# Front stage: order of the last tile's head evacuation on ScalarE and VectorE, and an earlier scale-down near the end of the tile loop

A Trainium2 kernel in raw Bass, reviewed for correctness before it was run.

## The reference

~~~python
import numpy as np
import jax
import jax.numpy as jnp
def _softmax(x, axis=-1):
    return jax.nn.softmax(x, axis=axis)
def _gelu(x):
    return jax.nn.gelu(x, approximate=True)
def _silu(x):
    return jax.nn.silu(x)
def _sigmoid(x):
    return jax.nn.sigmoid(x)
def _layernorm(x, axis=-1, eps=1e-05):
    m = jnp.mean(x, axis=axis, keepdims=True)
    v = jnp.var(x, axis=axis, keepdims=True)
    return (x - m) / jnp.sqrt(v + eps)
def _scatter_add(tgt, idx, src, axis=0):
    return tgt.at[idx].add(src)
def _segment_sum(src, seg, n):
    return jax.ops.segment_sum(src, seg, n)
kernel_name = 'mk_gnn_resnorm_d4_gnn_r8_872fdf'
def setup_inputs(seed: int=0):
    np.random.seed(seed)
    _w = jnp.asarray
    def _rec_inputs():
        import jax
        import jax.numpy as jnp
        _gk = jax.random.key(seed)
        x = -7.329e-05 + 0.9999 * jax.random.normal(jax.random.fold_in(_gk, 1), (1250, 1024), jnp.float32)
        _s = jax.random.randint(jax.random.fold_in(_gk, 2), (10000,), 0, 1250, jnp.int32)
        _d = jax.random.randint(jax.random.fold_in(_gk, 3), (10000,), 0, 1250, jnp.int32)
        _loop = jnp.arange(1250, dtype=jnp.int32)
        src = jnp.concatenate([_s, _d, _loop])
        dst = jnp.concatenate([_d, _s, _loop])
        _o = jnp.argsort(dst, stable=True)
        src = src[_o]
        dst = dst[_o]
        edge_weight = -0.000130211 + 0.031236 * jax.random.normal(jax.random.fold_in(_gk, 13), (21250,), jnp.float32)
        return (x, src, dst, edge_weight)
    x, src, dst, edge_weight = _rec_inputs()
    def _L0_gnn_setup():
        import jax, jax.numpy as jnp
        import numpy as np
        INDIM = 1024
        OUTDIM = 1024
        NNZ = 8192
        N = 6250
        key = jax.random.key(seed)
        k1, k2, k3, k4, k5 = jax.random.split(key, 5)
        x = jax.random.normal(k1, (N, INDIM), dtype=jnp.float32)
        stdv = np.sqrt(6.0 / (INDIM + OUTDIM))
        nnz_weight = jax.random.uniform(k2, (NNZ,), dtype=jnp.float32, minval=-stdv, maxval=stdv)
        bias = jax.random.normal(k3, (OUTDIM,), dtype=jnp.float32) * 0.02
        row = jax.random.randint(k4, (NNZ,), 0, OUTDIM, dtype=jnp.int64)
        col = jax.random.randint(k5, (NNZ,), 0, INDIM, dtype=jnp.int64)
        edge_index = jnp.stack([row, col])
        return {'x': x, 'nnz_weight': nnz_weight, 'bias': bias, 'edge_index': edge_index}
    _L0_gnn_all = _L0_gnn_setup()
    _L0_gnn_in = {k: v for k, v in _L0_gnn_all.items() if k in ('bias',)}
    del _L0_gnn_all
    def _L1_gnn_setup():
        import jax, jax.numpy as jnp
        import numpy as np
        N = 2500
        E = 40000
        IN = 1024
        HID = 256
        H = 4
        D = HID // H
        OUT = 1024
        EPS = 1e-06
        NEG_SLOPE = 0.2
        key = jax.random.key(seed)
        ks = jax.random.split(key, 8)
        x = jax.random.normal(ks[0], (N, IN), dtype=jnp.float32)
        edge_index = jax.random.randint(ks[1], (2, E), 0, N, dtype=jnp.int64)
        s = 0.02
        return {'x': x, 'edge_index': edge_index, 'rms_w': jnp.ones((IN,), dtype=jnp.float32), 'W_down': jax.random.normal(ks[2], (IN, HID), dtype=jnp.float32) * s, 'Wl': jax.random.normal(ks[3], (HID, HID), dtype=jnp.float32) * s, 'Wr': jax.random.normal(ks[4], (HID, HID), dtype=jnp.float32) * s, 'att': jax.random.normal(ks[5], (H, D), dtype=jnp.float32) * s, 'W_up': jax.random.normal(ks[6], (HID, OUT), dtype=jnp.float32) * s}
    _L1_gnn_all = _L1_gnn_setup()
    _L1_gnn_in = {k: v for k, v in _L1_gnn_all.items() if k in ('rms_w', 'W_down', 'Wl', 'Wr', 'att', 'W_up')}
    del _L1_gnn_all
    def _L2_gnn_setup():
        import jax, jax.numpy as jnp
        import numpy as np
        N_NODES = 1250
        N_EDGES = 20000
        DIM = 1024
        key = jax.random.key(seed)
        k1, k2, k3 = jax.random.split(key, 3)
        x = jax.random.normal(k1, (N_NODES, DIM), dtype=jnp.float32)
        edge_index = jax.random.randint(k2, (2, N_EDGES), 0, N_NODES, dtype=jnp.int64)
        W = jax.random.normal(k3, (DIM, DIM), dtype=jnp.float32) * (1.0 / np.sqrt(DIM))
        b = jnp.zeros((DIM,), dtype=jnp.float32)
        return {'x': x, 'edge_index': edge_index, 'W': W, 'b': b}
    _L2_gnn_all = _L2_gnn_setup()
    _L2_gnn_in = {k: v for k, v in _L2_gnn_all.items() if k in ('W', 'b')}
    del _L2_gnn_all
    def _L3_gnn_setup():
        import jax, jax.numpy as jnp
        import numpy as np
        N_NODES = 3125
        N_EDGES = 50000
        D = 1024
        def _sage_layer(h, edge_src, edge_dst, deg_inv, W_self, W_neigh, b):
            msg = h[edge_src]
            agg = jax.ops.segment_sum(msg, edge_dst, num_segments=h.shape[0])
            mean = agg * deg_inv[:, None]
            return h @ W_self + mean @ W_neigh + b
        key = jax.random.key(seed)
        ks = jax.random.split(key, 8)
        s = 1.0 / np.sqrt(D)
        return {'x': jax.random.normal(ks[0], (N_NODES, D), dtype=jnp.float32), 'edge_src': jax.random.randint(ks[1], (N_EDGES,), 0, N_NODES, dtype=jnp.int32), 'edge_dst': jax.random.randint(ks[2], (N_EDGES,), 0, N_NODES, dtype=jnp.int32), 'W_self0': jax.random.normal(ks[3], (D, D), dtype=jnp.float32) * s, 'W_neigh0': jax.random.normal(ks[4], (D, D), dtype=jnp.float32) * s, 'b0': jnp.zeros((D,), dtype=jnp.float32), 'W_self1': jax.random.normal(ks[5], (D, D), dtype=jnp.float32) * s, 'W_neigh1': jax.random.normal(ks[6], (D, D), dtype=jnp.float32) * s, 'b1': jnp.zeros((D,), dtype=jnp.float32)}
    _L3_gnn_all = _L3_gnn_setup()
    _L3_gnn_in = {k: v for k, v in _L3_gnn_all.items() if k in ('W_self0', 'W_neigh0', 'b0', 'W_self1', 'W_neigh1', 'b1')}
    del _L3_gnn_all
    return {'x': x, 'src': src, 'dst': dst, 'edge_weight': edge_weight, 'L0_gnn_bias': _L0_gnn_in['bias'], 'L1_gnn_rms_w': _L1_gnn_in['rms_w'], 'L1_gnn_W_down': _L1_gnn_in['W_down'], 'L1_gnn_Wl': _L1_gnn_in['Wl'], 'L1_gnn_Wr': _L1_gnn_in['Wr'], 'L1_gnn_att': _L1_gnn_in['att'], 'L1_gnn_W_up': _L1_gnn_in['W_up'], 'L2_gnn_W': _L2_gnn_in['W'], 'L2_gnn_b': _L2_gnn_in['b'], 'L3_gnn_W_self0': _L3_gnn_in['W_self0'], 'L3_gnn_W_neigh0': _L3_gnn_in['W_neigh0'], 'L3_gnn_b0': _L3_gnn_in['b0'], 'L3_gnn_W_self1': _L3_gnn_in['W_self1'], 'L3_gnn_W_neigh1': _L3_gnn_in['W_neigh1'], 'L3_gnn_b1': _L3_gnn_in['b1']}
def reference(x, src, dst, edge_weight, L0_gnn_bias, L1_gnn_rms_w, L1_gnn_W_down, L1_gnn_Wl, L1_gnn_Wr, L1_gnn_att, L1_gnn_W_up, L2_gnn_W, L2_gnn_b, L3_gnn_W_self0, L3_gnn_W_neigh0, L3_gnn_b0, L3_gnn_W_self1, L3_gnn_W_neigh1, L3_gnn_b1):
    import jax
    import jax.numpy as jnp
    def _L0_gnn_ref(x, nnz_weight, bias, edge_index):
        import jax, jax.numpy as jnp
        import numpy as np
        INDIM = 1024
        OUTDIM = 1024
        NNZ = 8192
        N = 6250
        row, col = (edge_index[0], edge_index[1])
        W = jnp.zeros((OUTDIM, INDIM), dtype=nnz_weight.dtype).at[row, col].add(nnz_weight)
        return x @ W.T + bias
    def _L1_gnn_ref(x, edge_index, rms_w, W_down, Wl, Wr, att, W_up):
        import jax, jax.numpy as jnp
        import numpy as np
        N = 2500
        E = 40000
        IN = 1024
        HID = 256
        H = 4
        D = HID // H
        OUT = 1024
        EPS = 1e-06
        NEG_SLOPE = 0.2
        n = x.shape[0]
        ms = jnp.mean(jnp.square(x), axis=-1, keepdims=True)
        x = x * jax.lax.rsqrt(ms + EPS) * rms_w
        x = x @ W_down
        loop = jnp.arange(n, dtype=edge_index.dtype)
        src = jnp.concatenate([edge_index[0], loop])
        dst = jnp.concatenate([edge_index[1], loop])
        xl = (x @ Wl).reshape(n, H, D)
        xr = (x @ Wr).reshape(n, H, D)
        msg = xl[src] + xr[dst]
        act = jnp.where(msg > 0, msg, NEG_SLOPE * msg)
        e = jnp.einsum('ehd,hd->eh', act, att)
        m = jax.ops.segment_max(e, dst, num_segments=n)
        p = jnp.exp(e - m[dst])
        denom = jax.ops.segment_sum(p, dst, num_segments=n)
        alpha = p / (denom[dst] + 1e-16)
        out = jax.ops.segment_sum(alpha[..., None] * xl[src], dst, num_segments=n)
        out = out.reshape(n, HID)
        return out @ W_up
    def _L2_gnn_ref(x, edge_index, W, b):
        import jax, jax.numpy as jnp
        import numpy as np
        N_NODES = 1250
        N_EDGES = 20000
        DIM = 1024
        n = x.shape[0]
        loops = jnp.arange(n, dtype=edge_index.dtype)
        src = jnp.concatenate([edge_index[0], loops])
        dst = jnp.concatenate([edge_index[1], loops])
        deg = jax.ops.segment_sum(jnp.ones_like(dst, dtype=x.dtype), dst, num_segments=n)
        dinv = jnp.where(deg > 0, jax.lax.rsqrt(deg), jnp.zeros_like(deg))
        norm = dinv[src] * dinv[dst]
        h = x @ W
        msg = h[src] * norm[:, None]
        out = jax.ops.segment_sum(msg, dst, num_segments=n) + b
        return jax.nn.relu(out)
    def _L3_gnn_ref(x, edge_src, edge_dst, W_self0, W_neigh0, b0, W_self1, W_neigh1, b1):
        import jax, jax.numpy as jnp
        import numpy as np
        N_NODES = 3125
        N_EDGES = 50000
        D = 1024
        def _sage_layer(h, edge_src, edge_dst, deg_inv, W_self, W_neigh, b):
            msg = h[edge_src]
            agg = jax.ops.segment_sum(msg, edge_dst, num_segments=h.shape[0])
            mean = agg * deg_inv[:, None]
            return h @ W_self + mean @ W_neigh + b
        N = x.shape[0]
        deg = jax.ops.segment_sum(jnp.ones_like(edge_dst, dtype=x.dtype), edge_dst, num_segments=N)
        deg_inv = 1.0 / jnp.maximum(deg, 1.0)
        h = jax.nn.relu(_sage_layer(x, edge_src, edge_dst, deg_inv, W_self0, W_neigh0, b0))
        out = _sage_layer(h, edge_src, edge_dst, deg_inv, W_self1, W_neigh1, b1)
        return out
    edge_index = jnp.stack([src, dst])
    x = _layernorm(x + _L0_gnn_ref(x, edge_weight, L0_gnn_bias, edge_index), axis=-1)
    x = _layernorm(x + _L1_gnn_ref(x, edge_index, L1_gnn_rms_w, L1_gnn_W_down, L1_gnn_Wl, L1_gnn_Wr, L1_gnn_att, L1_gnn_W_up), axis=-1)
    x = _layernorm(x + _L2_gnn_ref(x, edge_index, L2_gnn_W, L2_gnn_b), axis=-1)
    x = _layernorm(x + _L3_gnn_ref(x, src, dst, L3_gnn_W_self0, L3_gnn_W_neigh0, L3_gnn_b0, L3_gnn_W_self1, L3_gnn_W_neigh1, L3_gnn_b1), axis=-1)
    return x
_drawn_inputs = setup_inputs
def setup_inputs(seed=0):
    import zlib
    import numpy as np
    out = dict(_drawn_inputs(seed))
    spreads = {'L1_gnn_rms_w': (1.0, 0.6),
     'L2_gnn_b': (0.0, 0.1),
     'L3_gnn_b0': (0.0, 0.1),
     'L3_gnn_b1': (0.0, 0.1)}
    factors = {'L1_gnn_W_down': 3.25,
     'L1_gnn_Wl': 3.272,
     'L1_gnn_Wr': 8.0,
     'L1_gnn_att': 8.0,
     'L1_gnn_W_up': 3.268}
    for name, (base, spread) in spreads.items():
        noise = np.random.default_rng([zlib.crc32(name.encode()), seed]).standard_normal(out[name].shape)
        drawn = base * np.exp(spread * noise) if base else spread * noise
        out[name] = jnp.asarray(drawn.astype(out[name].dtype))
    for name, factor in factors.items():
        out[name] = (out[name] * factor).astype(out[name].dtype)
    return out
~~~

## The kernel before

This version passed the check below.

Parts that the change does not touch are left out, as marked.

~~~python
from contextlib import ExitStack
import concourse.bass as bass
from concourse import mybir
DT = mybir.dt
F32, F32R, I32 = DT.float32, DT.float32r, DT.int32
ALU = mybir.AluOpType
ACT = mybir.ActivationFunctionType
AX = mybir.AxisListType
P = 128
NODES, EDGES = 1250, 21250
FEAT, HID, HEADS = 1024, 256, 4
HEAD_DIM = HID // HEADS
BLOCKS = -(-NODES // P)
ROWS = BLOCKS * P
KB = FEAT // P
HALF = 512
PAIR = 2 * P
SUB = 63
SUBS = -(-NODES // SUB)
SUB_TILES = 10
WINDOW = SUB_TILES * P
GROUP = 32
ROW_GROUPS = 6
ROW_EDGES = GROUP * ROW_GROUPS
ROUNDS = -(-P * ROW_EDGES // WINDOW)
EDGES_HELD = (ROUNDS + 1) * WINDOW + P * ROW_EDGES
CELL = 11
CELL_VIEW = 2 * P
CELL_COLS = CELL * BLOCKS
BATCH = 4
BATCHES = -(-NODES // (CELL * BATCH))
CELLS = BATCH * BATCHES
WEIGHT_BATCHES = -(-FEAT // (CELL * BATCH))
CELL_ROUNDS = -(-P * ROW_EDGES // CELL_VIEW)
FIELDS = 3
KH = HID // P
FAR_EDGE = 32768.0
NO_NODE = 4 * ROWS
FAR = 1000.0
EPS = 1e-5
RMS_EPS = 1e-6
SLOPE = 0.2
BOUND = 40.0
BIG = 2.0 ** 100
class Memory:
    def __init__(self, nc, ctx, stage):
        self.nc, self.ctx, self.stage, self.named, self.gathered = nc, ctx, stage, [], []
    def sb(self, name, shape, dtype=F32, side=None):
        return self.ctx.enter_context(self.nc.sbuf_tensor(f"{self.stage}_{name}", shape, dtype, side=side))
    def ps(self, name, shape):
        return self.ctx.enter_context(self.nc.psum_tensor(f"{self.stage}_{name}", shape, F32))
    def sem(self, name):
        self.named.append(self.ctx.enter_context(self.nc.semaphore(f"{self.stage}_{name}")))
# ... lines 54 to 68 left out
def setup(nc, io, g, edge_fields):
    with ExitStack() as ctx:
# ... lines 71 to 124 left out
        def _(act):
            act.wait_ge(one_ready, 1)
            for part in range(2):
                nc.scalar.activation(g["counts_t"][:, part * BLOCKS // 2:(part + 1) * BLOCKS // 2, :],
                                     g["one"][:, :].unsqueeze(2).to_broadcast([P, BLOCKS // 2, ROWS]), ACT.Copy,
                                     scale=0.0)
            for part in range(2):
                clear_weights(nc, g, part)
        @block.vector
        def _(dve):
# ... lines 135 to 187 left out
            nc.vector.tensor_scalar(g["cell_row"][:, :], cell_first[:, :], 1.0 / GROUP, None, ALU.mult)\
                .then_inc(row_made, 1)
            nc.vector.tensor_tensor(cell_span[:, :], most[1][:, :], cell_first[:, :], ALU.subtract)\
                .then_inc(most_ready, 1)
            nc.vector.tensor_reduce(found[2][:, 0:2 * SUBS], sub_hit[:, :, :, :].rearrange("p t s g -> p (t s) g"),
# ... lines 193 to 202 left out
            nc.vector.tensor_scalar(g["node"][:, :], g["node"][:, :], lower[:, :], None, ALU.add)
            nc.vector.tensor_tensor(g["part_sign"][:, 1:2], below[:, 2:3], g["part_sign"][:, 0:1], ALU.subtract)
            nc.vector.scalar_tensor_tensor(out=below[:, 0:1], in0=lower[:, :], scalar=FAR, in1=row[:, :],
                                           op0=ALU.mult, op1=ALU.add)
# ... lines 207 to 231 left out
            nc.vector.tensor_tensor(edge_limits[:, SUBS:], edge_limits[:, SUBS:], edge_limits[:, 0:SUBS],
                                    ALU.subtract)
            nc.vector.tensor_copy(g["edge_first"][:, :], edge_limits[:, 0:SUBS])
            dve.drain()
# ... lines 236 to 258 left out
def clear_weights(nc, g, part):
    span = slice(part * WEIGHT_BATCHES // 2, (part + 1) * WEIGHT_BATCHES // 2)
    return nc.scalar.activation(g["weights_held"][0:CELL_COLS, span, :],
                                g["one"][0:CELL_COLS, :].unsqueeze(2)
                                .to_broadcast([CELL_COLS, WEIGHT_BATCHES // 2, BATCH * P]), ACT.Copy, scale=0.0)
def load_table(nc, g, function):
    nc.scalar.activation(g["table_loaded"][:, :], g["one"][:, :], function)
def build_graph(nc, g, edge_fields, wt_d, w_hi, w_lo, xt_first, xt_d):
    COUNT_LAG, FILL = 1, 8
# ... lines 268 to 271 left out
    with nc.Fori(0, rounds), ExitStack() as ctx:
# ... lines 273 to 333 left out
        def _(dve):
            nc.vector.memset(ones[:, :].bitcast(F32), 1.0)
            nc.vector.tensor_scalar(src_high[:, :], fields[:, :, 1], 7, None, ALU.logical_shift_right)
            nc.vector.tensor_scalar(key, fields[:, :, 0], g["cell_base"][0:CELLS, :], float(BLOCKS),
                                    ALU.subtract, ALU.mult)
            dve.drain()
            nc.vector.tensor_scalar(fields[:, :, 1], fields[:, :, 1], P - 1, None, ALU.bitwise_and)
# ... lines 341 to 391 left out
        def _(act):
            load_table(nc, g, ACT.Copy)
            act.wait_ge(weight_turned, 2)
            nc.scalar.activation(edge_weight[:, :, :].rearrange("p g t -> p t g"),
                                 turn_ps[1][:, 0:2 * CELLS].rearrange("p (t g) -> p t g", t=2), ACT.Copy)\
                .then_inc(weight_kept, 1)
            act.wait_ge(weight_kept, 1)
            def weigh_hot(b):
# ... lines 400 to 403 left out
                for t in range(2 * BATCH):
                    last = nc.scalar.activation(src_weight[s][:, t, :], src_hot[s][:, t, :].bitcast(F32), ACT.Copy,
                                                scale=edge_weight[:, b * BATCH + t // 2, t % 2:t % 2 + 1])
                last.then_inc(weighted_ready, 1)
            def split_weights(k):
                act.wait_ge(raw_ready[k], 16)
                nc.scalar.activation(w_hi[:, k, :], w_lo[:, k, :].bitcast(F32), ACT.Copy)
            for b in range(BATCHES):
                if b < WEIGHT_BATCHES:
# ... lines 413 to 480 left out
class WeightSplit:
# ... lines 482 to 496 left out
    def high(self, act, nc, blocks=None):
        for k in blocks or range(self.blocks):
            act.wait_ge(self.raw_ready[k % self.slots], 16 * (k // self.slots + 1))
            scale = 1.0 if self.scale is None else self.scale[:, k:k + 1]
            nc.scalar.activation(self.hi[:, k, :], self.raw[:, k % self.slots, :], ACT.Copy, scale=scale)\
                .then_inc(self.hi_ready, 1)
    def low(self, dve, nc):
        for k in range(self.blocks):
            dve.wait_ge(self.hi_ready, k + 1)
            scale = 1.0 if self.scale is None else self.scale[:, k:k + 1]
            nc.vector.scalar_tensor_tensor(out=self.lo[:, k, :], in0=self.raw[:, k % self.slots, :], scalar=scale,
                                           in1=self.hi[:, k, :].bitcast(F32), op0=ALU.mult,
                                           op1=ALU.subtract).then_inc(self.raw_free, 1)
    def wait(self, pe, k):
        pe.wait_ge(self.raw_free, k + 1)
# ... lines 512 to 521 left out
class Norm:
# ... lines 523 to 531 left out
    def program(self, dve, nc, out, x, n):
# ... lines 533 to 538 left out
        dve.drain()
        return nc.vector.tensor_scalar(out, x, self.mean_var[:, 0:1], self.rstd[:, :], ALU.subtract,
                                       ALU.mult)
def front_stage(nc, g, io, w_hi, w_lo, xt_first, x1_d, xl_d, xr_d, loop_d, best, summed, first_src, dst_wide):
    EARLY, CLEAR, LAST_FILL = BLOCKS - 3, 4, 48
    LAST_ROW = (BLOCKS - 1) * P
    with ExitStack() as ctx:
# ... lines 546 to 561 left out
        xl = m.sb("xl", [P, 2, HID])
        xr = [m.sb(f"xr_{part}", [P, 2, HID], F32R) for part in ("hi", "lo")]
        att_row = m.sb("att_row", [P, HID])
        loop_sum = m.sb("loop_sum", [P, HID])
# ... lines 566 to 573 left out
        xl_ps = m.ps("xl_ps", [P, HID])
        xr_ps = m.ps("xr_ps", [P, HID])
        names = "rms_ready bias_ready w_lo_ready xt_hi_ready xt_lo_ready multiplied y_ps_free bias_added normed turned " \
                "squared yt_hi_ready yt_lo_ready down_whole down_ready down_turned dt_hi_ready dt_lo_ready " \
                "xl_whole xl_ready xr_hi_ready xr_lo_ready xr_ready xr_whole att_ready best_clear first_loaded last_scored"
        s = {n: m.sem(n) for n in names.split()}
        x_ready, xt_ready, y_stored = m.sems("x_ready"), m.sems("xt_ready"), m.sems("y_stored")
# ... lines 581 to 606 left out
        def _(sp):
# ... lines 608 to 622 left out
            def store_heads(tile):
                u = tile % 2
                sp.wait_ge(s["xl_ready"], tile + 1)
                sp.dma_start(rows(xl_d, tile), xl[:, u, :]).then_inc(xl_stored[u], 16)
                sp.wait_ge(s["xr_lo_ready"], tile + 1)
                for d, part in zip(xr_d, xr):
                    sp.dma_start(rows(d, tile), part[:, u, :].bitcast(F32)).then_inc(xr_stored[u], 16)
                sp.wait_ge(s["xr_whole"], tile + 1)
# ... lines 631 to 672 left out
        def _(pe):
            def multiply(tile, half):
                u = tile % 2
                passes = [(part, k) for part in range(3) for k in range(KB)]
                for n in range(half * len(passes) // 2, (half + 1) * len(passes) // 2):
                    part, k = passes[n]
                    if n == 0:
                        pe.wait_ge(s["xt_hi_ready"], tile + 1)
                        pe.wait_ge(s["y_ps_free"], tile)
                    if part == 1 and k == 0:
                        pe.wait_ge(s["xt_lo_ready"], tile + 1)
                    if part == 2 and tile == 0:
                        pe.wait_ge(s["w_lo_ready"], k + 1)
                    held, weight = ((xt_hi, w_hi), (xt_lo, w_hi), (xt_hi, w_lo))[part]
                    for a in range(0, FEAT, HALF):
                        last = nc.tensor.matmul(y_ps[:, a:a + HALF], held[u][:, k, :], weight[:, k, a:a + HALF],
                                                start=(n == 0), stop=(n == len(passes) - 1))
                if half == 1:
                    last.then_inc(s["multiplied"], 1)
            def turn(tile):
                pe.wait_ge(s["normed"], tile + 1)
                if tile >= 1:
                    pe.wait_ge(s["yt_lo_ready"], tile)
                for k in range(KB):
                    last = nc.tensor.transpose(yt_ps[:, k * P:(k + 1) * P], y[:, tile % 2, k * P:(k + 1) * P],
                                               g["ident"][:, :])
                last.then_inc(s["turned"], 1)
            def multiply_turned(tile):
                pe.wait_ge(s["yt_lo_ready"], tile + 1)
                pe.wait_ge(s["down_ready"], tile)
                product(nc, down_ps, yt_hi, yt_lo, w, width=HID).then_inc(s["down_whole"], 1)
            def turn_down(tile):
                pe.wait_ge(s["down_ready"], tile + 1)
                pe.wait_ge(s["dt_lo_ready"], tile)
                for k in range(KH):
                    last = nc.tensor.transpose(dt_ps[:, k * P:(k + 1) * P], down[:, k * P:(k + 1) * P],
                                               g["ident"][:, :])
                last.then_inc(s["down_turned"], 1)
            def multiply_down(tile):
                pe.wait_ge(s["dt_lo_ready"], tile + 1)
                pe.wait_ge(s["xr_ready"], tile)
                product(nc, xl_ps, dt_hi, dt_lo, left, width=HID)
                product(nc, xr_ps, dt_hi, dt_lo, right, width=HID).then_inc(s["xl_whole"], 1)
            for tile in range(BLOCKS + 2):
                if tile < BLOCKS:
                    multiply(tile, 0)
                if tile >= 2:
                    turn_down(tile - 2)
                if 1 <= tile <= BLOCKS:
                    turn(tile - 1)
                if tile < BLOCKS:
                    multiply(tile, 1)
                if tile >= 2:
                    multiply_down(tile - 2)
                if 1 <= tile <= BLOCKS:
                    multiply_turned(tile - 1)
            pe.wait_ge(s["y_ps_free"], BLOCKS)
            for _ in range(LAST_FILL):
                nc.tensor.matmul(y_ps[:, 0:PAIR], g["mask"][:, :],
                                 g["att_wide"][:, :, :].rearrange("p k e -> p (k e)"), start=True, stop=True)
        @block.scalar
        def _(act):
            def split_x(tile):
                u = tile % 2
                if tile >= 1:
                    act.wait_ge(xt_ready[u], 16 * ((tile + 1) // 2 if u else tile // 2))
                if tile >= 2:
                    act.wait_ge(s["multiplied"], tile - 1)
                nc.scalar.activation(xt_hi[u][:, :, :], xt[u][:, :, :], ACT.Copy)\
                    .then_inc(s["xt_hi_ready"], 1)
            def square_sum(tile):
                u = tile % 2
                act.wait_ge(s["normed"], tile + 1)
                if tile >= 2:
                    act.wait_ge(s["down_ready"], tile - 1)
                nc.scalar.activation(square[:, :], y[:, u, :], ACT.Square, accum_out=rms[:, u, 0:1])
                act.drain()
                nc.scalar.activation(rms[:, u, 1:2], rms[:, u, 0:1], ACT.Sqrt, scale=1.0 / FEAT,
                                     bias=g["rms_eps"][:, :]).then_inc(s["squared"], 1)
            def take_turned(tile):
                act.wait_ge(s["turned"], tile + 1)
                if tile >= 1:
                    act.wait_ge(s["down_whole"], tile)
                nc.scalar.activation(yt_hi[:, :, :].rearrange("p b n -> p (b n)"), yt_ps[:, :], ACT.Copy)\
                    .then_inc(s["yt_hi_ready"], 1)
            def take_down(tile):
                act.wait_ge(s["down_turned"], tile + 1)
                if tile >= 1:
                    act.wait_ge(s["xl_whole"], tile)
                nc.scalar.activation(dt_hi[:, :, :].rearrange("p b n -> p (b n)"), dt_ps[:, :], ACT.Copy)\
                    .then_inc(s["dt_hi_ready"], 1)
            def take_heads(tile):
                u = tile % 2
                act.wait_ge(s["xl_whole"], tile + 1)
                if tile >= 2:
                    act.wait_ge(xr_stored[u], 48 * (tile // 2))
                nc.scalar.activation(xr[0][:, u, :], xr_ps[:, :], ACT.Copy).then_inc(s["xr_hi_ready"], 1)
                if tile >= 2:
                    act.wait_ge(xl_stored[u], 16 * (tile // 2))
                nc.scalar.activation(xl[:, u, :], xl_ps[:, :], ACT.Copy).then_inc(s["xl_ready"], 1)
            split_x(0)
            load_table(nc, g, ACT.Sqrt)
            split_x(1)
            for tile in range(BLOCKS + 2):
                if tile >= 2:
                    take_heads(tile - 2)
                if tile < BLOCKS:
                    norm.root(act, nc, g, tile + 1)
                    square_sum(tile)
                if tile == 0:
                    act.wait_ge(s["rms_ready"], 16)
                    for split in (w, left, right):
                        split.high(act, nc)
                if tile == 0:
                    take_turned(0)
                if tile + 2 < BLOCKS:
                    split_x(tile + 2)
                if 1 <= tile <= BLOCKS:
                    take_down(tile - 1)
                if 1 <= tile < BLOCKS:
                    take_turned(tile)
            scores_stored(act, BLOCKS - 1)
            own_scores(act, EARLY * P // SUB, LAST_ROW // SUB)
            own_scores(act, LAST_ROW // SUB, LAST_ROW // SUB + 1, LAST_ROW % SUB)
            act.wait_ge(s["xr_whole"], BLOCKS)
            last_scores(act, 1)
            messages_stored(act, BLOCKS)
            own_messages(act, EARLY * P // SUB, SUBS, range(HEADS // 2, HEADS))
        @block.vector
        def _(dve):
            def split_x(tile):
                u = tile % 2
                dve.wait_ge(s["xt_hi_ready"], tile + 1)
                if tile >= 2:
                    dve.wait_ge(s["multiplied"], tile - 1)
                nc.vector.tensor_tensor(xt_lo[u][:, :, :], xt[u][:, :, :],
                                        xt_hi[u][:, :, :].bitcast(F32), ALU.subtract).then_inc(s["xt_lo_ready"], 1)
            def add_bias(tile):
                u = tile % 2
                dve.wait_ge(x_ready[u], 16 * (tile // 2 + 1))
                nc.vector.tensor_tensor(x[:, u, :], x[:, u, :], bias[:, :], ALU.add).then_inc(s["bias_added"], 1)
            def finish(tile):
                u = tile % 2
                dve.wait_ge(s["bias_added"], tile + 1)
                if tile >= 2:
                    dve.wait_ge(y_stored[u], 16 * (tile // 2))
                    dve.wait_ge(s["squared"], tile - 1)
                    dve.wait_ge(s["turned"], tile - 1)
                dve.wait_ge(s["multiplied"], tile + 1)
                nc.vector.tensor_tensor(y[:, u, :], y_ps[:, :], x[:, u, :], ALU.add).then_inc(s["y_ps_free"], 1)
                dve.drain()
                norm.program(dve, nc, y[:, u, :], y[:, u, :], tile + 1).then_inc(s["normed"], 1)
            def scale_down(tile):
                u = tile % 2
                dve.wait_ge(s["squared"], tile + 1)
                nc.vector.reciprocal(rms[:, u, 1:2], rms[:, u, 1:2])
                dve.drain()
                dve.wait_ge(s["down_whole"], tile + 1)
                if tile >= 1:
                    dve.wait_ge(s["down_turned"], tile)
                nc.vector.tensor_scalar(down[:, :], down_ps[:, :], rms[:, u, 1:2], None, ALU.mult)\
                    .then_inc(s["down_ready"], 1)
            def take_turned(tile):
                dve.wait_ge(s["yt_hi_ready"], tile + 1)
                nc.vector.tensor_tensor(yt_lo[:, :, :].rearrange("p b n -> p (b n)"), yt_ps[:, :],
                                        yt_hi[:, :, :].rearrange("p b n -> p (b n)").bitcast(F32),
                                        ALU.subtract).then_inc(s["yt_lo_ready"], 1)
            def take_down(tile):
                dve.wait_ge(s["dt_hi_ready"], tile + 1)
                nc.vector.tensor_tensor(dt_lo[:, :, :].rearrange("p b n -> p (b n)"), dt_ps[:, :],
                                        dt_hi[:, :, :].rearrange("p b n -> p (b n)").bitcast(F32),
                                        ALU.subtract).then_inc(s["dt_lo_ready"], 1)
            def take_heads(tile):
                u = tile % 2
                dve.wait_ge(s["xr_hi_ready"], tile + 1)
                nc.vector.tensor_tensor(xr[1][:, u, :], xr_ps[:, :], xr[0][:, u, :].bitcast(F32), ALU.subtract)\
                    .then_inc(s["xr_lo_ready"], 1)
                dve.wait_ge(s["xl_ready"], tile + 1)
                nc.vector.tensor_tensor(loop_sum[:, :], xr_ps[:, :], xl[:, u, :], ALU.add)\
                    .then_inc(s["xr_ready"], 1)
                dve.drain()
                nc.vector.scalar_tensor_tensor(out=loop_sum[:, :], in0=loop_sum[:, :], scalar=SLOPE,
                                               in1=loop_sum[:, :], op0=ALU.mult, op1=ALU.max)
                dve.drain()
                nc.vector.tensor_tensor(loop_sum[:, :], loop_sum[:, :], att_row[:, :], ALU.mult)
                dve.drain()
                nc.vector.tensor_reduce(loop_score[:, u, :].rearrange("p (t k) -> p k t", t=2),
                                        loop_sum[:, :].rearrange("p (k t d) -> p k t d", k=KH, t=2),
                                        AX.X, ALU.add).then_inc(s["xr_whole"], 1)
            split_x(0)
            for k in range(KB):
                nc.vector.tensor_tensor(w_lo[:, k, :], w_lo[:, k, :].bitcast(F32), w_hi[:, k, :].bitcast(F32),
                                        ALU.subtract).then_inc(s["w_lo_ready"], 1)
            split_x(1)
            dve.wait_ge(s["bias_ready"], 16)
            add_bias(0)
            for tile in range(BLOCKS + 2):
                if tile < BLOCKS:
                    finish(tile)
                if tile >= 2:
                    take_heads(tile - 2)
                if 1 <= tile <= BLOCKS:
                    scale_down(tile - 1)
                if tile == 0:
                    for split in (w, left, right):
                        split.low(dve, nc)
                    dve.wait_ge(s["att_ready"], 16)
                    add_bias(1)
                    take_turned(0)
                if tile + 2 < BLOCKS:
                    split_x(tile + 2)
                    add_bias(tile + 2)
                if 1 <= tile <= BLOCKS:
                    take_down(tile - 1)
                if 1 <= tile < BLOCKS:
                    take_turned(tile)
                if tile == CLEAR:
                    nc.vector.memset(best[:, :, :], 0.0)
                    nc.vector.memset(summed[:, :, :, :], 1.0).then_inc(s["best_clear"], 1)
def attention_stage(nc, g, src_d, dst_d, xl_d, xr_d, best, summed, x1_d, mixed_d, fetched, first_src, dst_wide):
    PAIRS_HELD = SUB_TILES // 2
    LAST = SUBS * PAIRS_HELD
    MIX_MID, MIX_END, FIRST_FILL, LAST_FILL = 4, 7, 32, 24
    RAWS = len(fetched.raw)
    FETCH_VISITS, SPLIT_VISITS = (4, 4, 5, 5, 6, 8, 11, 14, 17, 19), (5, 8, 11, 14, 17)
    AHEAD_VISIT, AHEAD_NEEDS = 14, -(-len(fetched.mixed) * P // SUB)
    rounds = nc.values_load(g["rounds"][0:1, 1:2], min_val=1, max_val=ROUNDS)
    with nc.Fori(0, rounds) as again, ExitStack() as ctx:
        m = Memory(nc, ctx, "attention")
        def slots(name, shape, dtype=F32, n=2):
            return [m.sb(f"{name}{s}", shape, dtype) for s in range(n)]
        src = [first_src] + slots("src", [P, SUB_TILES], I32)
        dst = slots("dst", [P, SUB_TILES], I32, 3)
        xr = slots("xr", [P, HID], F32R, 3)
        got = slots("got", [P, SUB_TILES, HID], F32, 3)
        hot_t = slots("hot_t", [P, WINDOW], F32R, 3)
        scaled = slots("scaled", [P, KH * PAIR])
        bent = slots("bent", [P, KH * PAIR], F32, 3)
        bent_r = slots("bent_r", [P, KH * PAIR], F32R, 3)
        pair_max = slots("pair_max", [P, PAIRS_HELD, KH])
        new_max = m.sb("new_max", [P, KH])
        new_best = slots("new_best", [P, KH], F32R)
        fall = slots("fall", [P, KH])
        shift = slots("shift", [P, KH, 2], F32R)
        clamped = slots("clamped", [P, SUB_TILES, HEADS])
        keep = slots("keep", [SUB, HEADS])
        hot = slots("hot", [P, SUB_TILES + 1, SUB])
        weighted = slots("weighted", [P, SUB_TILES, HEADS, HEAD_DIM + 1])
        inverse = m.sb("inverse", [SUB, HEADS])
        mixed = slots("mixed", [SUB, HID])
        nothing = m.sb("nothing", [ROWS - SUB * SUBS, HID])
        message_ps = [m.ps(f"message_ps{s}", [P, KH, PAIR]) for s in range(2)]
        spread_ps = [m.ps(f"spread_ps{s}", [P, KH, PAIR]) for s in range(2)]
        score_ps = [m.ps(f"score_ps{s}", [P, SUB_TILES + 1, HEADS]) for s in range(2)]
        mix_ps = [m.ps(f"mix_ps{s}", [2 * SUB, HEADS, HEAD_DIM + 1]) for s in range(2)]
        cleared, nothing_made, nothing_stored = (m.sem(n) for n in "cleared nothing_made nothing_stored".split())
        src_ready, dst_ready, xr_ready, raw_ready = (
            m.sems(f"{n}_ready", k) for n, k in (("src", 3), ("dst", 3), ("xr", 3), ("raw", RAWS)))
        dst_wide_ready, w_high_ready, w_low_ready, next_loaded, ahead_loaded = (
            m.sem(n) for n in "dst_wide_ready w_high_ready w_low_ready next_loaded ahead_loaded".split())
        got_ready = [m.sems(f"got_ready{s}_", PAIRS_HELD) for s in range(3)]
        m.gathered = [sem for slot in got_ready for sem in slot]
        hot_t_ready, message_ready, scaled_ready, bent_ready, bent_r_ready, scored, maxed = (
            m.sem(n) for n in "hot_t_ready message_ready scaled_ready bent_ready bent_r_ready scored maxed".split())
        shift_ready, shifted, clamp_ready, exp_ready, keep_ready, hot_ready = (
            m.sem(n) for n in "shift_ready shifted clamp_ready exp_ready keep_ready hot_ready".split())
        weighed, mixed_in, out_ready = (m.sem(n) for n in "weighed mixed_in out_ready".split())
        mixed_stored = m.sems("mixed_stored")
        block = m.block(gpsimd_works=True)
        @block.sync
        def _(sp):
            def load(j):
                base = sp.value_load(g["edge_first"][0:1, j:j + 1], min_val=0, max_val=P * ROW_EDGES - GROUP)
                edge = sp.snap(base + again * WINDOW, min_val=0, max_val=EDGES_HELD - WINDOW)
                window = bass.ds(edge, WINDOW)
                if j >= 3:
                    sp.wait_ge(got_ready[j % 3][PAIRS_HELD - 1], 32 * (j // 3))
                if j >= 1:
                    sp.dma_start(src[j % 3][:, :], src_d[window].rearrange("(p t) -> p t", p=P))\
                        .then_inc(src_ready[j % 3], 16)
                    sp.wait_ge(hot_t_ready, j)
                    sp.dma_start(dst_wide[:, :], dst_d[window].partition_broadcast(P)).then_inc(dst_wide_ready, 16)
                if j >= 3:
                    sp.wait_ge(shifted, j - 2)
                else:
                    sp.wait_ge(cleared, j + 1)
                for part in range(2):
                    sp.dma_start(xr[j % 3][part * SUB:(part + 1) * SUB, :].bitcast(F32),
                                 xr_d[part][j * SUB:(j + 1) * SUB, :]).then_inc(xr_ready[j % 3], 16)
                if j >= 3:
                    sp.wait_ge(hot_ready, j - 2)
                sp.dma_start(dst[j % 3][:, :], dst_d[window].rearrange("(p t) -> p t", p=P))\
                    .then_inc(dst_ready[j % 3], 16)
            def fetch(k):
                if k >= RAWS:
                    sp.wait_ge(w_low_ready, k - RAWS + 1)
                sp.dma_start(fetched.raw[k % RAWS][:, :], fetched.rows[k]).then_inc(raw_ready[k % RAWS], 16)
# ... lines 970 to 1028 left out
        def _(pe):
            def messages(i):
# ... lines 1031 to 1046 left out
                for k in range(KH):
                    last = nc.tensor.matmul(message_ps[b][:, k, :], xr[s][:, k * P:(k + 1) * P],
                                            hot_t[s][:, q * PAIR:(q + 1) * PAIR], start=False,
                                            stop=(k == KH - 1), skip_group_check=True)
# ... lines 1051 to 1132 left out
        def _(act):
            load_table(nc, g, ACT.Exp)
            def scale(i):
# ... lines 1136 to 1139 left out
                nc.scalar.activation(scaled[b][:, :], message_ps[b][:, :, :].rearrange("p k e -> p (k e)"),
                                     ACT.Copy, scale=SLOPE).then_inc(scaled_ready, 1)
            def bend(i):
                c = i % 3
                act.wait_ge(bent_ready, i + 1)
                if i >= 3:
                    act.wait_ge(scored, i - 2)
                nc.scalar.activation(bent_r[c][:, :], bent[c][:, :], ACT.Copy).then_inc(bent_r_ready, 1)
            def exponentials(j):
                b = j % 2
# ... lines 1150 to 1160 left out
            def high(k):
                act.wait_ge(raw_ready[k % RAWS], 16 * (k // RAWS + 1))
                nc.scalar.activation(fetched.hi[k], fetched.raw[k % RAWS][:, :], ACT.Copy).then_inc(w_high_ready, 1)
            for i in range(LAST + PAIRS_HELD):
                j, q = i // PAIRS_HELD, i % PAIRS_HELD
# ... lines 1166 to 1174 left out
        def _(dve):
            def clear(s):
                nc.vector.memset(xr[s][:, :].bitcast(F32), 0.0).then_inc(cleared, 1)
                nc.vector.memset(hot_t[s][:, :].bitcast(F32), 1.0)
            def find_nodes(j):
# ... lines 1180 to 1199 left out
            def take_best(j):
# ... lines 1201 to 1208 left out
                now = new_best[b][:, :].bitcast(F32)
                nc.vector.tensor_tensor(fall[b][:, :], best[:, j, :], now, ALU.subtract)
                nc.vector.tensor_tensor(shift[b][:, :, :], now.unsqueeze(2).to_broadcast([P, KH, 2]),
                                        g["part_sign"][:, :].unsqueeze(1).to_broadcast([P, KH, 2]), ALU.mult)
# ... lines 1213 to 1257 left out
            def low(k):
                dve.wait_ge(w_high_ready, k + 1)
                nc.vector.tensor_tensor(fetched.lo[k], fetched.raw[k % RAWS][:, :], fetched.hi[k].bitcast(F32),
                                        ALU.subtract).then_inc(w_low_ready, 1)
            clear(0)
            dve.drain()
# ... lines 1264 to 1309 left out
GCN, GCN_SUM, SELF, NEIGH, HIDDEN_SUM, SELF_NEXT, NEIGH_NEXT, LAST_SUM = range(8)
def layers_stage(nc, g, io, mixed_d, x1_d, x2_d, x3_d, self_d, hidden_d, out_d, fetched):
    DENSE, SUMS, TURNED = (GCN, SELF, NEIGH, SELF_NEXT, NEIGH_NEXT), (GCN_SUM, HIDDEN_SUM, LAST_SUM), (SELF, SELF_NEXT)
    PHASES, LAST = 8, BLOCKS - 1
    MIXED_SLOTS, UP_SLOTS, UP_AHEAD, MIXED_AHEAD = len(fetched.mixed), 3, 2, 3
    SPLIT, RAWS = len(fetched.w_hi), len(fetched.raw)
    WEIGHTS = {SELF: io["L3_gnn_W_self0"], NEIGH: io["L3_gnn_W_neigh0"], SELF_NEXT: io["L3_gnn_W_self1"],
               NEIGH_NEXT: io["L3_gnn_W_neigh1"]}
    STORED = {GCN: x2_d, GCN_SUM: x3_d, SELF: self_d, HIDDEN_SUM: hidden_d, SELF_NEXT: self_d, LAST_SUM: out_d}
    NORMED = (GCN, GCN_SUM, LAST_SUM)
    BIASES = {GCN_SUM: io["L2_gnn_b"], SELF: io["L3_gnn_b0"], SELF_NEXT: io["L3_gnn_b1"]}
    EVEN, ODD = range(0, BLOCKS, 2), range(1, BLOCKS, 2)
    SIDE_LOADS = ([(GCN_SUM, 0), (SELF, 0)] + [(HIDDEN_SUM, t) for t in EVEN] + [(SELF_NEXT, 0)]
                  + [(LAST_SUM, t) for t in EVEN])
    REST_LOADS = ([(GCN_SUM, t) for t in range(BLOCKS)] + [(HIDDEN_SUM, t) for t in ODD]
# ... lines 1325 to 1335 left out
    with ExitStack() as ctx:
# ... lines 1337 to 1618 left out
        def _(act):
            load_table(nc, g, ACT.Sqrt)
            def weight_high(phase, k):
# ... lines 1622 to 1628 left out
                elif phase != GCN:
                    act.wait_ge(multiplied, unit(phase, 0))
                nc.scalar.activation(w_hi[k], raw[r % RAWS], ACT.Copy).then_inc(w_high_ready, 1)
            def take_mixed(t):
                act.wait_ge(mixed_turned, t + 1)
                if t >= 2:
                    act.wait_ge(up_multiplied, t - 1)
                nc.scalar.activation(mixed_hi[t % 2][:, :, :].rearrange("p b n -> p (b n)"), mixed_turn(t), ACT.Copy)\
                    .then_inc(mixed_high, 1)
            def take_turned(phase, t):
# ... lines 1639 to 1643 left out
                elif phase in TURNED:
                    act.wait_ge(multiplied, unit(phase, 0))
                nc.scalar.activation(hi[t], turn_ps[:, :], ACT.Copy).then_inc(turned_high, 1)
            def take_dense(phase, t):
                n = unit(phase, t)
                act.wait_ge(multiplied, n + 1)
                scale = g["root"][:, t:t + 1] if phase == GCN else 1.0
                nc.scalar.activation(hi[t], y_ps[n % 2][:, :], ACT.Copy, scale=scale).then_inc(dense_high, 1)
            take_mixed(0)
            take_mixed(1)
# ... lines 1654 to 1683 left out
        def _(dve):
            def weight_low(phase, k):
                r = raw_number(phase, k)
                dve.wait_ge(w_high_ready, r + 1)
                nc.vector.tensor_tensor(w_lo[k], raw[r % RAWS], w_hi[k].bitcast(F32), ALU.subtract)\
                    .then_inc(w_low_ready, 1)
            def take_mixed(t):
                dve.wait_ge(mixed_high, t + 1)
                nc.vector.tensor_tensor(mixed_lo[t % 2][:, :, :].rearrange("p b n -> p (b n)"), mixed_turn(t),
                                        mixed_hi[t % 2][:, :, :].rearrange("p b n -> p (b n)").bitcast(F32),
                                        ALU.subtract).then_inc(mixed_low, 1)
            def take_turned(phase, t):
                dve.wait_ge(turned_high, turn_number(phase, t) + 1)
                nc.vector.tensor_tensor(lo[t], turn_ps[:, :], hi[t].bitcast(F32), ALU.subtract).then_inc(turned_low, 1)
            def take_dense(phase, t):
                n = unit(phase, t)
                dve.wait_ge(dense_high, (DENSE.index(phase) // 2) * BLOCKS + t + 1)
                scale = g["root"][:, t:t + 1] if phase == GCN else 1.0
                nc.vector.scalar_tensor_tensor(out=lo[t], in0=y_ps[n % 2][:, :], scalar=scale, in1=hi[t].bitcast(F32),
                                               op0=ALU.mult, op1=ALU.subtract).then_inc(y_ps_free, 1)
            def add_loops(t):
                dve.wait_ge(counts_ready[t % 2], 16 * (t // 2 + 1))
# ... lines 1706 to 1771 left out
            def finish_last():
# ... lines 1773 to 1788 left out
                for h in range(2):
                    columns = slice(h * HALF, (h + 1) * HALF)
                    nc.vector.tensor_scalar(out[:, columns], out[:, columns], norm.mean_var[:, 0:1], norm.rstd[:, :],
                                            ALU.subtract, ALU.mult).then_inc(half_normed, 1)
            take_mixed(0)
            take_mixed(1)
# ... lines 1795 to 1836 left out
def graph_layers(nc, io, out):
    def dram(name, shape):
        return nc.dram_tensor(name, shape, F32, kind="Internal").ap()
# ... lines 1840 to 1899 left out
def kernel(**inputs):
# ... lines 1901 to 1928 left out
    io = {n: nc.dram_tensor(f"in_{n}", a.shape, mybir.dt.from_np(a.dtype), kind="ExternalInput").ap()
          for n, a in arrays.items()}
    out = nc.dram_tensor("out", (ROWS, FEAT), F32, kind="ExternalOutput").ap()
# ... lines 1932 to 1935 left out
~~~

## The change

The change shortens the tail of the front stage. For the last tile ScalarE evacuates `xl` before the high part of `xr`, and VectorE forms the self-loop sum as soon as `xl` is ready, computing the low part of `xr` afterwards. At tile `BLOCKS - 1` VectorE also runs `scale_down` before `take_heads`, so that TensorE gets the `down` operand of the next transpose sooner. All other tiles keep the old order.

~~~diff
--- before.py
+++ after.py
@@ -765,12 +765,15 @@
                 u = tile % 2
                 act.wait_ge(s["xl_whole"], tile + 1)
                 if tile >= 2:
                     act.wait_ge(xr_stored[u], 48 * (tile // 2))
-                nc.scalar.activation(xr[0][:, u, :], xr_ps[:, :], ACT.Copy).then_inc(s["xr_hi_ready"], 1)
+                if tile < BLOCKS - 1:
+                    nc.scalar.activation(xr[0][:, u, :], xr_ps[:, :], ACT.Copy).then_inc(s["xr_hi_ready"], 1)
                 if tile >= 2:
                     act.wait_ge(xl_stored[u], 16 * (tile // 2))
                 nc.scalar.activation(xl[:, u, :], xl_ps[:, :], ACT.Copy).then_inc(s["xl_ready"], 1)
+                if tile == BLOCKS - 1:
+                    nc.scalar.activation(xr[0][:, u, :], xr_ps[:, :], ACT.Copy).then_inc(s["xr_hi_ready"], 1)
             split_x(0)
             load_table(nc, g, ACT.Sqrt)
             split_x(1)
             for tile in range(BLOCKS + 2):
@@ -843,14 +846,20 @@
                                         dt_hi[:, :, :].rearrange("p b n -> p (b n)").bitcast(F32),
                                         ALU.subtract).then_inc(s["dt_lo_ready"], 1)
             def take_heads(tile):
                 u = tile % 2
-                dve.wait_ge(s["xr_hi_ready"], tile + 1)
-                nc.vector.tensor_tensor(xr[1][:, u, :], xr_ps[:, :], xr[0][:, u, :].bitcast(F32), ALU.subtract)\
-                    .then_inc(s["xr_lo_ready"], 1)
+                if tile < BLOCKS - 1:
+                    dve.wait_ge(s["xr_hi_ready"], tile + 1)
+                if tile < BLOCKS - 1:
+                    nc.vector.tensor_tensor(xr[1][:, u, :], xr_ps[:, :], xr[0][:, u, :].bitcast(F32), ALU.subtract)\
+                        .then_inc(s["xr_lo_ready"], 1)
                 dve.wait_ge(s["xl_ready"], tile + 1)
                 nc.vector.tensor_tensor(loop_sum[:, :], xr_ps[:, :], xl[:, u, :], ALU.add)\
                     .then_inc(s["xr_ready"], 1)
+                if tile == BLOCKS - 1:
+                    dve.wait_ge(s["xr_hi_ready"], tile + 1)
+                    nc.vector.tensor_tensor(xr[1][:, u, :], xr_ps[:, :], xr[0][:, u, :].bitcast(F32), ALU.subtract)\
+                        .then_inc(s["xr_lo_ready"], 1)
                 dve.drain()
                 nc.vector.scalar_tensor_tensor(out=loop_sum[:, :], in0=loop_sum[:, :], scalar=SLOPE,
                                                in1=loop_sum[:, :], op0=ALU.mult, op1=ALU.max)
                 dve.drain()
@@ -868,11 +877,13 @@
             add_bias(0)
             for tile in range(BLOCKS + 2):
                 if tile < BLOCKS:
                     finish(tile)
+                if tile == BLOCKS - 1:
+                    scale_down(tile - 1)
                 if tile >= 2:
                     take_heads(tile - 2)
-                if 1 <= tile <= BLOCKS:
+                if 1 <= tile <= BLOCKS and tile != BLOCKS - 1:
                     scale_down(tile - 1)
                 if tile == 0:
                     for split in (w, left, right):
                         split.low(dve, nc)
~~~

## The check

The check is the build for the chip, then a run in the instruction-level simulator with its race detector on. The run must end, and the outputs must be finite and agree with the reference within bounds. The ways it can end:

A. it passes
B. a data race: two accesses to the same memory (SBUF, PSUM or DRAM) that nothing orders, a PSUM bank conflict among them
C. a semaphore race: a wait that different increments can meet, or an increment or clear that is not ordered with a wait and can change what the wait sees
D. deadlock or hang: instructions wait on each other for ever, whether the build finds the cycle, the simulator stops, or the run times out
E. NaN or inf turns up in an output or on the way
F. wrong values: finite, but they differ from the reference by more than the check allows
G. a read of memory that was never written or still holds another tile's data, or an access out of bounds
H. the build refuses the kernel: no space, an operand or instruction that the hardware rules do not allow, or a check of the builder such as low-precision accumulation
I. the chip stops the program with an error

## The review, before the run

`BLOCKS` is 10. The special cases are therefore `take_heads(9)`, run at loop trip 11, and `scale_down(8)`, which now precedes `take_heads(7)` at trip 9.

**Hoisted scale_down, deadlock.** `scale_down(8)` waits for `squared` 9, `down_whole` 9 and `down_turned` 8.
- `squared` 9 comes from ScalarE trip 8, after `finish(8)`.
- `down_turned` 8 is `turn_down(7)` on TensorE trip 9. It needs `down_ready` 8 and `dt_lo_ready` 7, both produced by VectorE by trip 8.
- `down_whole` 9 is `multiply_turned(8)`, which follows `multiply_down(7)`. Together they need `dt_lo_ready` 8, `xr_ready` 7, `yt_lo_ready` 9 and `down_ready` 8. VectorE supplies all four by the end of trip 8.

None of these needs `take_heads(7)`, so there is no cycle. `take_heads(7)` still precedes `multiply_down(8)`, which waits for `xr_ready` 8.

**Buffers around the hoist.** `down` is guarded by `down_turned`, and `down_ps` by `down_ready`. The drain inside `scale_down(8)` no longer stands between the reduce of `take_heads(7)` and the next write of `loop_sum`. That write waits for `xl_ready` 9. The chain back runs through `xl_whole` and `dt_lo_ready` 9 to a VectorE instruction issued after the reduce, so the reuse is ordered.

**Counts.** Every tile still increments `xr_hi_ready`, `xl_ready`, `xr_lo_ready`, `xr_ready` and `xr_whole` once each. No count changes.

**Early xr_ready.** On tile 9 `xr_ready` fires before the `xr[1]` subtraction has read `xr_ps`. The visible consumer is `pe.wait_ge(s["xr_ready"], tile)` in `multiply_down`, whose largest target is 9. Value 10 releases no overwrite, and the closing fill matmuls write only `y_ps`.

**SBUF slots.** ScalarE still waits for `xr_stored[u]` and `xl_stored[u]` before it writes the slots. VectorE writes `xr[1]` only after `xr_hi_ready` 10. `store_heads` waits for `xl_ready`, then `xr_lo_ready`, then `xr_whole`, and each still follows its data. The remaining `dve.drain()` still separates the write of `loop_sum` from its in-place update.

**xr_ps on tile 9, the least trusted place.** In the old order VectorE touched `xr_ps` only after `xr_hi_ready`, when ScalarE's read of that bank had completed. While ScalarE then read `xl_ps`, VectorE read `xr_ps`, a separate tensor.

In the new order ScalarE issues `nc.scalar.activation(xl[:, u, :], xl_ps[:, :], ACT.Copy).then_inc(s["xl_ready"], 1)`. It follows at once with the copy of `xr_ps` into `xr[0]`. VectorE waits only for `xl_ready` 10 and runs `nc.vector.tensor_tensor(loop_sum[:, :], xr_ps[:, :], xl[:, u, :], ALU.add)`. Its wait for `xr_hi_ready` 10 comes after that instruction.

Both engines are thus released by the same event and read the same 256 columns of `xr_ps` on all 128 partitions. No semaphore orders the two reads in either direction. The overlap is near certain: VectorE has nothing else left at trip 11 and is already waiting. By the documented ScalarE and VectorE cost formulas, 256 columns from PSUM take about 360 to 390 ns on either engine.

As a pure data race, two reads are harmless and the values would be right. As a bank access they are not: the Trainium skill's page "PSUM — Partial Sum Buffer" says two different engines on one bank and quadrant collide even when both only read. The open question is whether the race detector applies that rule to two reads. The visible earlier code does not settle it, since its paired reads of one PSUM tensor, such as `yt_ps` and `dt_ps`, go ScalarE first and then VectorE behind a semaphore.

**Numerics, shapes and space.** The operands and formulas are the same, only reordered. VectorE still has one PSUM input per instruction. There are no new tensors, and nothing unwritten is read.

Chances: A 0.34, B 0.58, C 0.01, D 0.03, E 0.005, F 0.015, G 0.01, H 0.005, I 0.005.

Forecast: B

## The result

The version failed with a data race.

~~~text
PsumBankConflict: PSUM bank conflict (core 0): DVE READ(front_xr_ps) and the earlier Activation READ(front_xr_ps) both use PSUM bank 7, partitions 0-31, and nothing orders them: the earlier instruction is Activation instruction #300 and engine DVE is only synchronized with Activation instructions through #299. Two engines may not access one 2048-byte PSUM bank within the same 32-partition quadrant at the same time, reads included and whether or not their bytes overlap (here partitions 0-127 on Activation and 0-127 on DVE): the bank is one single-ported RAM per partition and the hardware does not arbitrate. On trn2 the NEFF runs to completion and NRT reports TRAINIUM_NC_ERROR_TYPE_PSUM_COLLISION (NRT_EXEC_COMPLETED_WITH_ERR, code 1004), a colliding read can return corrupted data and a colliding Activation or DVE write is mostly dropped; measured for every pairing of a PE write, an Activation read or write and a DVE read or write in one block, clean across quadrants and across banks. Order the two with a semaphore wait, or put them on different banks. (neuron-cc's scheduler fences such pairs, in a pass concourse does not run; Tile serializes the accesses to each PSUM bank.)
Prior Instruction I-3295 : ACT Activation out=[dt.float32r@front_xr_hi_set+256:[[512, 128], [1, 256]]] in=[dt.float32@front_xr_ps_set:[[256, 128], [1, 256]], 0, 1, 0] func=ActivationFunctionType.Copy  update:S[front_xr_hi_ready]++1
Current Instruction I-3729 : DVE TensorTensor wait:S[front_xl_ready]>=10 out=[dt.float32@front_loop_sum_set:[[256, 128], [1, 256]]] in=[dt.float32@front_xr_ps_set:[[256, 128], [1, 256]], dt.float32@front_xl_set+256:[[512, 128], [1, 256]]] op=AluOpType.add  update:S[front_xr_ready]++1
~~~

## The repair

A later version passed the same check. Against the failing version:

~~~diff
--- before.py
+++ after.py
@@ -760,25 +760,22 @@
                 if tile >= 1:
                     act.wait_ge(s["xl_whole"], tile)
                 nc.scalar.activation(dt_hi[:, :, :].rearrange("p b n -> p (b n)"), dt_ps[:, :], ACT.Copy)\
                     .then_inc(s["dt_hi_ready"], 1)
             def take_heads(tile):
                 u = tile % 2
                 act.wait_ge(s["xl_whole"], tile + 1)
                 if tile >= 2:
                     act.wait_ge(xr_stored[u], 48 * (tile // 2))
-                if tile < BLOCKS - 1:
-                    nc.scalar.activation(xr[0][:, u, :], xr_ps[:, :], ACT.Copy).then_inc(s["xr_hi_ready"], 1)
+                nc.scalar.activation(xr[0][:, u, :], xr_ps[:, :], ACT.Copy).then_inc(s["xr_hi_ready"], 1)
                 if tile >= 2:
                     act.wait_ge(xl_stored[u], 16 * (tile // 2))
                 nc.scalar.activation(xl[:, u, :], xl_ps[:, :], ACT.Copy).then_inc(s["xl_ready"], 1)
-                if tile == BLOCKS - 1:
-                    nc.scalar.activation(xr[0][:, u, :], xr_ps[:, :], ACT.Copy).then_inc(s["xr_hi_ready"], 1)
             split_x(0)
             load_table(nc, g, ACT.Sqrt)
             split_x(1)
             for tile in range(BLOCKS + 2):
                 if tile >= 2:
                     take_heads(tile - 2)
                 if tile < BLOCKS:
                     norm.root(act, nc, g, tile + 1)
                     square_sum(tile)
@@ -841,30 +838,24 @@
                                         yt_hi[:, :, :].rearrange("p b n -> p (b n)").bitcast(F32),
                                         ALU.subtract).then_inc(s["yt_lo_ready"], 1)
             def take_down(tile):
                 dve.wait_ge(s["dt_hi_ready"], tile + 1)
                 nc.vector.tensor_tensor(dt_lo[:, :, :].rearrange("p b n -> p (b n)"), dt_ps[:, :],
                                         dt_hi[:, :, :].rearrange("p b n -> p (b n)").bitcast(F32),
                                         ALU.subtract).then_inc(s["dt_lo_ready"], 1)
             def take_heads(tile):
                 u = tile % 2
-                if tile < BLOCKS - 1:
-                    dve.wait_ge(s["xr_hi_ready"], tile + 1)
-                if tile < BLOCKS - 1:
-                    nc.vector.tensor_tensor(xr[1][:, u, :], xr_ps[:, :], xr[0][:, u, :].bitcast(F32), ALU.subtract)\
-                        .then_inc(s["xr_lo_ready"], 1)
+                dve.wait_ge(s["xr_hi_ready"], tile + 1)
+                nc.vector.tensor_tensor(xr[1][:, u, :], xr_ps[:, :], xr[0][:, u, :].bitcast(F32), ALU.subtract)\
+                    .then_inc(s["xr_lo_ready"], 1)
                 dve.wait_ge(s["xl_ready"], tile + 1)
                 nc.vector.tensor_tensor(loop_sum[:, :], xr_ps[:, :], xl[:, u, :], ALU.add)\
                     .then_inc(s["xr_ready"], 1)
-                if tile == BLOCKS - 1:
-                    dve.wait_ge(s["xr_hi_ready"], tile + 1)
-                    nc.vector.tensor_tensor(xr[1][:, u, :], xr_ps[:, :], xr[0][:, u, :].bitcast(F32), ALU.subtract)\
-                        .then_inc(s["xr_lo_ready"], 1)
                 dve.drain()
                 nc.vector.scalar_tensor_tensor(out=loop_sum[:, :], in0=loop_sum[:, :], scalar=SLOPE,
                                                in1=loop_sum[:, :], op0=ALU.mult, op1=ALU.max)
                 dve.drain()
                 nc.vector.tensor_tensor(loop_sum[:, :], loop_sum[:, :], att_row[:, :], ALU.mult)
                 dve.drain()
                 nc.vector.tensor_reduce(loop_score[:, u, :].rearrange("p (t k) -> p k t", t=2),
                                         loop_sum[:, :].rearrange("p (k t d) -> p k t d", k=KH, t=2),
                                         AX.X, ALU.add).then_inc(s["xr_whole"], 1)
~~~

## Which parts matter

Each of these was run through the same check:

- only the part of the repair at lines 769 to 770 (from `if tile < BLOCKS - 1:`) of the failing version: failed with a data race ("RaceCondition: Single-core race (core 0) / WRITE(front_xr_hi) without proper synchronization with prior op WRITE(front_xr_hi) which is Activation instruction #299, but this WRITE is only synchronized with Activation instructions through #298. / Prior Instruction I-3293 : ACT Activation wait:S[front_xr_stored1]>=192 out=[dt.float32r@front_xr_hi_set+256:[[512, 128], [1, 256]]] in=[dt.float32@front_xr_ps_set:[[256, 128], [1, 256]], 0, 1, 0] func=ActivationFunctionType.Copy  update:S[front_xr_hi_ready]++1")
- only the part of the repair at lines 774 to 775 (from `if tile == BLOCKS - 1:`) of the failing version: deadlocked ("DeadlockException: Deadlock detected! / simulate(): machine quiescent with 6 timeline(s) still parked — deadlock: /   core 0 I-1825: parked on SemWait { wait: SyncWait { sync_type: semaphore, id: 180, ant_name: Some("front_xr_lo_ready"), wait_mode: sem_ge_imm, wait_value: Some(10), wait_reg: None }, receive_overhead_ns: 0 }")
- only the part of the repair at lines 850 to 854 (from `if tile < BLOCKS - 1:`) of the failing version: failed with a data race ("RaceCondition: Single-core race (core 0) / WRITE(front_xr_lo) without proper synchronization with prior op WRITE(front_xr_lo) which is DVE instruction #385, but this WRITE is only synchronized with DVE instructions through #384. / Prior Instruction I-3729 : DVE TensorTensor wait:S[front_xr_hi_ready]>=10 out=[dt.float32r@front_xr_lo_set+256:[[512, 128], [1, 256]]] in=[dt.float32@front_xr_ps_set:[[256, 128], [1, 256]], dt.float32@front_xr_hi_set+256:[[512, 128], [1, 256]]] op=AluOpType.subtract  update:S[front_xr_lo_ready]++1")
- the repair without its part at lines 769 to 770 (from `if tile < BLOCKS - 1:`) of the failing version: deadlocked ("DeadlockException: Deadlock detected! / simulate(): machine quiescent with 7 timeline(s) still parked — deadlock: /   core 0 I-1825: parked on SemWait { wait: SyncWait { sync_type: semaphore, id: 180, ant_name: Some("front_xr_lo_ready"), wait_mode: sem_ge_imm, wait_value: Some(10), wait_reg: None }, receive_overhead_ns: 0 }")
- the repair without its part at lines 774 to 775 (from `if tile == BLOCKS - 1:`) of the failing version: failed with a data race ("RaceCondition: Single-core race (core 0) / WRITE(front_xr_hi) without proper synchronization with prior op WRITE(front_xr_hi) which is Activation instruction #299, but this WRITE is only synchronized with Activation instructions through #298. / Prior Instruction I-3293 : ACT Activation wait:S[front_xr_stored1]>=192 out=[dt.float32r@front_xr_hi_set+256:[[512, 128], [1, 256]]] in=[dt.float32@front_xr_ps_set:[[256, 128], [1, 256]], 0, 1, 0] func=ActivationFunctionType.Copy  update:S[front_xr_hi_ready]++1")
- the repair without its part at lines 850 to 854 (from `if tile < BLOCKS - 1:`) of the failing version: deadlocked ("DeadlockException: Deadlock detected! / simulate(): machine quiescent with 5 timeline(s) still parked — deadlock: /   core 0 I-1825: parked on SemWait { wait: SyncWait { sync_type: semaphore, id: 180, ant_name: Some("front_xr_lo_ready"), wait_mode: sem_ge_imm, wait_value: Some(10), wait_reg: None }, receive_overhead_ns: 0 }")

## Why

**The lines.** The fault needs two lines on the tile-9 path, one on each engine.

On ScalarE, `take_heads(9)` runs the `xl` copy with `.then_inc(s["xl_ready"], 1)`. It then issues `nc.scalar.activation(xr[0][:, u, :], xr_ps[:, :], ACT.Copy)` with no wait in between. On VectorE, `take_heads(9)` waits only for `dve.wait_ge(s["xl_ready"], tile + 1)`, and its next instruction adds `xr_ps` to `xl`. The wait for `xr_hi_ready` comes after that add.

**How the message arises.** In the message the `xr_ps` copy is Activation #300, so the `xl` copy before it is #299. The wait `S[front_xl_ready]>=10` is met by #299, so VectorE is "only synchronized with Activation instructions through #299". The add reads `front_xr_ps` on 128 partitions while nothing orders it against #300. Both reads are in bank 7, and the checker applies its rule to reads as well.

Before the change, the copy of `xr_ps` preceded the copy of `xl_ps`. VectorE's first touch of `xr_ps` waited for `xr_hi_ready`, so every VectorE read came after ScalarE's.

**The repair.** It restores both `take_heads` functions to one order for all tiles. This is a cure: each VectorE read of `xr_ps` on tile 9 again follows ScalarE's read of it, at the price of giving up that reordering. The early `scale_down(tile - 1)` at tile `BLOCKS - 1` stays in the passing version, so it is not a fault by itself.

**The partial runs.**
- Only lines 769 to 770: ScalarE copies `xr[0]` twice on tile 9, and the checker reports an unordered second write of `front_xr_hi`. The repair without 774 to 775 has the same double copy and the same message.
- Only lines 774 to 775: no `xr[0]` copy is left for tile 9, so `xr_hi_ready` stays at 9. VectorE stops at its late wait for 10, ahead of the subtraction. The sync engine, in `store_heads(9)`, waits for `xr_lo_ready` 10, which that subtraction would have raised. The repair without 769 to 770 lacks the same copy, and there VectorE stops at the restored early wait.
- Only lines 850 to 854: VectorE subtracts twice, and the second write of `front_xr_lo` is reported. The add lies between the two subtractions and drew no bank conflict, although ScalarE still copied `xr_ps` last. The early wait for `xr_hi_ready` had ordered it.
- The repair without 850 to 854: the guard skips the early subtraction and the late block is gone, so `xr_lo_ready` stays at 9 and `store_heads(9)` waits for ever. By the code VectorE reaches the add there with only its `xl_ready` wait, and no conflict was reported, because ScalarE's `xr_ps` copy again came first.

The last two runs suggest that either engine's half of the ordering is enough against the bank conflict. The single parts fail because they duplicate or drop an instruction.

**What is not settled.** Restoring only the two ScalarE parts, 769 to 770 with 774 to 775, and keeping VectorE's late subtraction should also pass; not run. Keeping the new ScalarE order and moving the `xr_hi_ready` wait before the add is another candidate; not run. The late VectorE block was not tried as a part by itself.

## On a chip

Yes, if the two reads overlap in time, which the shared release by the `xl` copy makes likely. The Trainium skill's page "PSUM — Partial Sum Buffer" reports that a ScalarE read and a VectorE read of one bank and quadrant raise `PSUM_COLLISION`, end the run with status 1004 and mostly return wrong data. The overlap on a chip for this kernel was not measured.

## The review in hindsight

The review forecast B and found the exact pair: ScalarE's late copy of `xr_ps` and VectorE's add, the latter released by `xl_ready` 10. The deciding step was to list what each engine does after that one increment, and to see that the `xr_hi_ready` wait now stands behind the add. It also applied the bank rule to reads instead of stopping at the fact that neither read writes the bytes the other one reads.

It held 0.34 for a pass because it could not tell whether the checker counts read against read. The message says it does, "reads included".

One small gap is real. The review called `xr_ps` "a separate tensor" when it described the old overlap, where ScalarE reads `xl_ps` while VectorE reads `xr_ps`. Separate tensors clear that overlap only if they lie in separate banks, and the review did not say so. The earlier version's pass supports that they do. The clearance of the early `scale_down` held: the repaired version keeps it and passes.

## What to carry to other kernels

When a change swaps two PSUM evacuations on one engine, list every wait on another engine that relied on the old order, because a semaphore on the later copy may also have covered the earlier one. Treat two reads of one PSUM bank within the same 32-partition quadrant by different engines as a conflict that needs a semaphore, even though they share no written byte. When undoing such a reorder, restore and remove the paired copies together: the partial undos above each left a copy or subtraction done twice or never done.
